# A change to a kernel

A Trainium2 kernel in raw Bass. Each change is traced through the code before it is run; then its result is given, and at the end why.

## The inputs

From the reference program:

~~~python
kernel_name = 'mk_conv_seq_d2_conv_nchw512_r2_c2f2f8'
_drawn_inputs = setup_inputs
def setup_inputs(seed: int=0):
    np.random.seed(seed)
    _w = jnp.asarray
    def _rec_inputs():
        import jax
        import jax.numpy as jnp
        _gk = jax.random.key(seed)
        x = -0.0002928 + 1 * jax.random.normal(jax.random.fold_in(_gk, 1), (8, 256, 32, 32), jnp.float32)
        return x
    x = _rec_inputs()
    def _L0_conv_setup():
        import jax, jax.numpy as jnp
        import numpy as np
        NUM_HEADS = 8
        NUM_GROUPS = 32
        EPS = 1e-05
        key = jax.random.key(seed)
        ks = jax.random.split(key, 7)
        B, C, Hs, Ws = (8, 256, 32, 32)
        x = jax.random.normal(ks[0], (B, C, Hs, Ws), jnp.float32)
        gn_w = 1.0 + 0.02 * jax.random.normal(ks[1], (C,), jnp.float32)
        gn_b = 0.02 * jax.random.normal(ks[2], (C,), jnp.float32)
        qkv_w = 0.02 * jax.random.normal(ks[3], (3 * C, C), jnp.float32)
        qkv_b = 0.02 * jax.random.normal(ks[4], (3 * C,), jnp.float32)
        proj_w = 0.02 * jax.random.normal(ks[5], (C, C), jnp.float32)
        proj_b = 0.02 * jax.random.normal(ks[6], (C,), jnp.float32)
        return {'x': x, 'gn_w': gn_w, 'gn_b': gn_b, 'qkv_w': qkv_w, 'qkv_b': qkv_b, 'proj_w': proj_w, 'proj_b': proj_b}
    _L0_conv_all = _L0_conv_setup()
    _L0_conv_in = {k: v for k, v in _L0_conv_all.items() if k in ('gn_w', 'gn_b', 'qkv_w', 'qkv_b', 'proj_w', 'proj_b')}
    del _L0_conv_all
    def _L1_conv_setup():
        import jax, jax.numpy as jnp
        import numpy as np
        key = jax.random.key(seed)
        k1, k2, k3, k4, k5 = jax.random.split(key, 5)
        B, C, H, W = (4, 256, 32, 32)
        Cq = C // 8
        x = jax.random.normal(k1, (B, C, H, W), dtype=jnp.float32)
        Wq = jax.random.normal(k2, (Cq, C), dtype=jnp.float32) * (1.0 / np.sqrt(C))
        Wk = jax.random.normal(k3, (Cq, C), dtype=jnp.float32) * (1.0 / np.sqrt(C))
        Wv = jax.random.normal(k4, (C, C), dtype=jnp.float32) * (1.0 / np.sqrt(C))
        gamma = jax.random.normal(k5, (1,), dtype=jnp.float32) * 0.1
        return {'x': x, 'Wq': Wq, 'Wk': Wk, 'Wv': Wv, 'gamma': gamma}
    _L1_conv_all = _L1_conv_setup()
    _L1_conv_in = {k: v for k, v in _L1_conv_all.items() if k in ('Wq', 'Wk', 'Wv', 'gamma')}
    del _L1_conv_all
    return {'x': x, 'L0_conv_gn_w': _L0_conv_in['gn_w'], 'L0_conv_gn_b': _L0_conv_in['gn_b'], 'L0_conv_qkv_w': _L0_conv_in['qkv_w'], 'L0_conv_qkv_b': _L0_conv_in['qkv_b'], 'L0_conv_proj_w': _L0_conv_in['proj_w'], 'L0_conv_proj_b': _L0_conv_in['proj_b'], 'L1_conv_Wq': _L1_conv_in['Wq'], 'L1_conv_Wk': _L1_conv_in['Wk'], 'L1_conv_Wv': _L1_conv_in['Wv'], 'L1_conv_gamma': _L1_conv_in['gamma']}
def setup_inputs(seed=0):
    import zlib
    import numpy as np
    out = dict(_drawn_inputs(seed))
    spreads = {}
    factors = {'L0_conv_gn_w': 8.0,
     'L0_conv_gn_b': 8.0,
     'L0_conv_qkv_w': 8.0,
     'L0_conv_qkv_b': 8.0,
     'L0_conv_proj_w': 7.49,
     'L0_conv_proj_b': 49.869}
    for name, (base, spread) in spreads.items():
        noise = np.random.default_rng([zlib.crc32(name.encode()), seed]).standard_normal(out[name].shape)
        drawn = base * np.exp(spread * noise) if base else spread * noise
        out[name] = jnp.asarray(drawn.astype(out[name].dtype))
    for name, factor in factors.items():
        out[name] = (out[name] * factor).astype(out[name].dtype)
    return out
~~~

## The kernel

This version passes the check below.

~~~python
from contextlib import ExitStack
import concourse.bass as bass
from concourse import mybir
F32 = mybir.dt.float32
F32R = mybir.dt.float32r
I32 = mybir.dt.int32
ACT = mybir.ActivationFunctionType
ALU = mybir.AluOpType
AX = mybir.AxisListType
P = 128
B, C, T = 8, 256, 1024
KT = C // P
HEADS, CH = 8, 32
GROUPS = 2
GH = HEADS // GROUPS
HALF = T // 2
SB = T // P
QUARTER = T // 4
EPS = 1e-5
NEWTON = 3
SCALE = float(CH) ** -0.25
HI_HI_LO = 3 * CH
ROWS = HI_HI_LO + 2
L0_UNITS, L1_UNITS = 64, 8
SLOTS = L0_UNITS + L1_UNITS
STACK_DMAS = 6 * GH
PRING = 6
L1_AT = 48
PIECES, PIECES1 = 4, 2
PIECE = HALF // PIECES
def spread(plan, start, end, entries):
    for i, e in enumerate(entries):
        plan[start + i * (end - start) // len(entries)].append(e)
def max_entries(g, c):
    return [("M", g, c, j, tb, h) for j in range(GH) for tb in range(4) for h in range(2)] + [("MC", g, c), ("T", g, c)]
def plan_of(kind):
    plan = [[] for _ in range(SLOTS)]
    before, after = kind != "first", kind in ("first", "steady")
    chunk = {(g, c): max_entries(g, c) for g in range(GROUPS) for c in range(2)}
    maxima1 = [("M1", tb, h) for tb in range(SB) for h in range(2)] + [("MC1",), ("T1",)]
    qk = [[("QK", t, g, n) if n < 2 else ("HL", t, g) for t in range(2) for n in range(3)] for g in range(GROUPS)]
    early = 16
    def sums(g, c, at):
        plan[at].append(("SUM", g, c))
        for p in range(PIECES):
            plan[at + 1 + p].append(("R", g, c, p))
    def sums1():
        for c in range(4):
            at = L1_AT + 4 + 2 * c
            plan[at].append(("SUM1", c))
            for p in range(PIECES1):
                plan[at + 1 + p].append(("R1", c, p))
    if kind == "prologue":
        plan[0] = [("BN", 0), ("BN", 1), ("AGG",), ("G1",), ("G2",), ("NORM",), ("H", 0), ("H", 1)]
        plan[1] = qk[0]
        plan[2] = [("VT", 0, q) for q in range(2)] + [("PB",)]
        plan[3] = chunk[0, 0][:-1]
        plan[4] = chunk[0, 1][:8]
        plan[5] = chunk[0, 0][-1:] + qk[1]
        plan[6] = chunk[0, 1][8:early]
        return plan
    if kind != "first":
        plan[0] += [("A", 3, 0), ("A", 3, 1)]
    if kind == "epilogue":
        sums(1, 1, 2)
        spread(plan, 7, 8, [("P", m, n) for n in range(2) for m in range(KT)])
        spread(plan, 8, 9, [("QK1", n) for n in range(2)] + [("VT1", q) for q in range(4)])
        spread(plan, 9, 10, maxima1)
        sums1()
        return plan
    if before:
        sums(1, 1, 2)
        spread(plan, 7, 13, [("P", m, n) for n in range(2) for m in range(KT)] + [("QK1", n) for n in range(2)])
        spread(plan, 28, 29, [("VT1", 0)])
        spread(plan, 33, 47, [("VT1", q) for q in range(1, 4)])
    spread(plan, 3, 7, [("VT", 1, q) for q in range(2)])
    if after:
        for at, e in ((10, ("BN", 0)), (12, ("BN", 1)), (14, ("AGG",)), (15, ("G1",)), (16, ("G2",)), (17, ("NORM",)),
                      (19, ("H", 0)), (20, ("H", 1))):
            plan[at].append(e)
        spread(plan, 24, 36, [e for e in qk[0] if e[0] == "QK"])
        spread(plan, 34, 38, [("HL", t, 0) for t in range(2)])
        spread(plan, 58, 64, qk[1][:3])
        spread(plan, 64, 70, qk[1][3:])
        spread(plan, 42, 43, [("VT", 0, 0)])
        spread(plan, 57, 58, [("VT", 0, 1)])
    for ci, n in enumerate((14, 30, 46)):
        for pair in range(2):
            plan[n + 1 + pair].append(("A", ci, pair))
    sums(0, 0, 18)
    sums(0, 1, 35)
    sums(1, 0, 50)
    if before:
        sums1()
    spread(plan, 0, 9, chunk[0, 1][early:])
    spread(plan, 9, 27, chunk[1, 0])
    if before:
        spread(plan, 21, 43, maxima1)
    spread(plan, 27, 46, chunk[1, 1])
    if after:
        spread(plan, 46, 62, chunk[0, 0])
        spread(plan, 63, 72, chunk[0, 1][:early])
    return plan
NO_BANK = ("MC", "MC1", "BN", "AGG", "NORM", "H", "HL", "A", "R", "R1")
SCALAR_USES = ("QK", "VT", "VT1", "SUM", "SUM1")
def attention(nc, x, qkv_wT, qkv_b, gn_w, gn_b, proj_wT, proj_b, wqT, wkT, wvT, gamma, ident_in, gavg_in, out):
    x_v = x.rearrange("b (k p) t -> b p k t", p=P)
    out_v = out.rearrange("b (k p) t -> b p k t", p=P)
    kinds = ("prologue", "first", "steady", "last", "epilogue")
    plans = {k: plan_of(k) for k in kinds}
    banks = {k: [e for slot in plans[k] for e in slot if e[0] not in NO_BANK] for k in kinds}
    place = {k: {e: i for i, e in enumerate(banks[k])} for k in kinds}
    users = {"w": lambda e: True, "a": lambda e: e[0] in SCALAR_USES, "d": lambda e: e[0] not in SCALAR_USES}
    size = {u: {k: sum(map(of, banks[k])) for k in kinds} for u, of in users.items()}
    turn = {k: {e: sum(map(users["a" if e[0] in SCALAR_USES else "d"], banks[k][:i + 1]))
                for i, e in enumerate(banks[k])} for k in kinds}
    def w_base(kind, b, user="w"):
        n = size[user]
        if kind == "prologue":
            return 0
        if kind == "first":
            return n["prologue"]
        steady = n["prologue"] + n["first"] - n["steady"]
        if kind == "epilogue":
            return steady + n["steady"] * (B - 1) + n["last"]
        return n["steady"] * b + steady
    with ExitStack() as ctx:
        def sb(name, shape, dt=F32):
            return ctx.enter_context(nc.sbuf_tensor(name, shape, dt))
        def sem(name):
            return ctx.enter_context(nc.semaphore(name))
        wqkv = sb("wqkv", [P, KT, 3 * C])
        wproj = sb("wproj", [P, KT, C])
        wqk1 = sb("wqk1", [P, KT, 2 * CH])
        wv1 = sb("wv1", [P, KT, C])
        qkvb = sb("qkvb", [P, 3 * KT])
        qkbs = sb("qkbs", [P, 4])
        gnw = sb("gnw", [P, KT])
        gnb = sb("gnb", [P, KT])
        projb = sb("projb", [P, KT])
        outb = sb("outb", [P, KT])
        gam = sb("gam", [P, 1])
        ident = sb("ident", [P, P])
        gavg = sb("gavg", [P, P])
        ones = sb("ones", [P, P])
        xa = sb("xa", [P, KT, T])
        h = sb("h", [P, KT, T])
        y = sb("y", [P, KT, T])
        part_hi = sb("part_hi", [P, 2, T], F32R)
        part_lo = sb("part_lo", [P, 2, T])
        qs = [sb(f"qs{g}", [P, GH, T], F32R) for g in range(GROUPS)]
        ks = [sb(f"ks{g}", [P, GH, T], F32R) for g in range(GROUPS)]
        qs1 = sb("l1_qs", [P, T], F32R)
        ks1 = sb("l1_ks", [P, T], F32R)
        vt = sb("vt", [P, SB, C])
        vt1 = sb("l1_vt", [P, SB, C])
        probs = sb("probs", [P, PRING, T])
        acc = sb("acc", [P, 2, 2, T])
        attn = sb("attn", [P, KT, T])
        raw1 = sb("raw1", [P, 4, KT, QUARTER])
        rec = sb("rec", [P, HALF])
        rec1 = sb("rec1", [P, 2, QUARTER])
        acc1 = acc[:, 1, 0, :]
        bst = sb("bst", [P, KT, 2, 6])
        mv = sb("mv", [P, KT, 2])
        mu = sb("mu", [P, KT])
        dev = sb("dev", [P, KT])
        dev2 = sb("dev2", [P, KT])
        vpd = sb("vpd", [P, KT])
        rstd = sb("rstd", [P, KT])
        var = sb("var", [P, KT])
        half = sb("half", [P, KT], I32)
        aff_a = sb("aff_a", [P, KT])
        mua = sb("mua", [P, KT])
        aff_b = sb("aff_b", [P, KT])
        carry = sb("carry", [P, 1])
        mpart = sb("mpart", [P, 16, 2])
        mcol = sb("mcol", [P, 16])
        mpart1 = sb("mpart_l1", [P, SB, 2])
        mcol1 = sb("mcol_l1", [P, SB])
        mrow = [[sb(f"mrow{g}{c}", [16, 2, P], F32R) for c in range(2)] for g in range(GROUPS)]
        mrow1 = sb("mrow1", [SB, 2, P], F32R)
        st = ctx.enter_context(nc.psum_tensor("st", [P, 2, T], F32))
        work = ctx.enter_context(nc.psum_tensor("work", [P, 3, HALF], F32))
        pv = ctx.enter_context(nc.psum_tensor("pv", [P, HALF], F32))
        s_norm_const = sem("s_norm_const")
        s_const = sem("s_const")
        s_ones = sem("s_ones")
        s_x = sem("s_x")
        s_y = sem("s_y")
        s_stats = sem("s_stats")
        s_rsqrt = sem("s_rsqrt")
        s_h = sem("s_h")
        s_w = sem("s_w")
        s_wd = sem("s_wd")
        s_wa = sem("s_wa")
        s_part = sem("s_part")
        s_scaled = sem("s_scaled")
        s_hi = sem("s_hi")
        s_hi1 = sem("s_hi1")
        s_stack = [sem(f"s_stack{g}") for g in range(GROUPS)]
        s_stack1 = sem("s_l1_stack")
        s_mc = [[sem(f"s_mc{g}{c}") for c in range(2)] for g in range(GROUPS)]
        s_mhi = [[sem(f"s_mhi{g}{c}") for c in range(2)] for g in range(GROUPS)]
        s_mrow = [[sem(f"s_mrow{g}{c}") for c in range(2)] for g in range(GROUPS)]
        s_mc1 = sem("s_mc1")
        s_mhi1 = sem("s_mhi1")
        s_mrow1 = sem("s_mrow1")
        s_st0 = sem("s_st0")
        s_st1 = sem("s_st1")
        s_exp0 = sem("s_exp0")
        s_exp1 = sem("s_exp1")
        s_pv0 = sem("s_pv0")
        s_pv1 = sem("s_pv1")
        s_copy0 = sem("s_copy0")
        s_copy1 = sem("s_copy1")
        s_add0 = sem("s_add0")
        s_addv = sem("s_addv")
        s_add1 = sem("s_add1")
        s_rec = sem("s_rec")
        s_norm = sem("s_norm")
        s_done1 = sem("s_done1")
        s_rec1 = sem("s_rec1")
        s_sc1 = sem("s_sc1")
        s_out = [sem(f"s_out{c}") for c in range(4)]
        ADDS0 = 12 * 4
        ADDS1 = 3 * 4
        L1_CHUNK = L1_AT // 16
        def wait_used(eng, e, kind, b):
            if e[0] in SCALAR_USES:
                eng.wait_ge(s_wa, w_base(kind, b, "a") + turn[kind][e])
            else:
                eng.wait_ge(s_wd, w_base(kind, b, "d") + turn[kind][e])
        def unit_use(n):
            if L1_AT <= n < L1_AT + L1_UNITS:
                return 1, n - L1_AT
            return 0, (n if n < L1_AT else n - L1_UNITS)
        def wait_unit_done(eng, sem0, sem1, n, b):
            layer, i = unit_use(n)
            if layer:
                eng.wait_ge(sem1, L1_UNITS * (b - 1) + i + 1)
            else:
                eng.wait_ge(sem0, L0_UNITS * b + i + 1)
        def wait_added(eng, i, b):
            ci, blk, pair = i // 16, i % 16 // 2, i % 2
            if blk == SB - 1:
                eng.wait_ge(s_addv, 8 * b + 2 * ci + pair + 1)
            else:
                eng.wait_ge(s_add0, ADDS0 * b + 12 * ci + 2 * (max(blk, 1) - 1) + pair + 1)
        def last_slot(ci):
            return 16 * ci + 15 + (L1_UNITS if ci >= L1_CHUNK else 0)
        def slots_of(kind):
            if kind == "prologue":
                return []
            if kind == "epilogue":
                return list(range(L1_AT, L1_AT + L1_UNITS))
            return [n for n in range(SLOTS) if kind != "first" or not L1_AT <= n < L1_AT + L1_UNITS]
        def stack_rows(eng, g, t):
            stack = (qs, ks)[t][g]
            hi, lo = part_hi[:, t, :].bitcast(F32), part_lo[:, t, :]
            for r, src in enumerate((hi, hi, lo) if t == 0 else (hi, lo, hi)):
                for j in range(GH):
                    eng.dma_start(stack[CH * r:CH * (r + 1), j, :].bitcast(F32),
                                  src[CH * j:CH * (j + 1), :]).then_inc(s_stack[g], 16)
        def run_steps(eng, step):
            step("prologue", -1)
            step("first", 0)
            with eng.Fori(1, B - 1) as b:
                step("steady", b)
            step("last", B - 1)
            step("epilogue", B)
        block = ctx.enter_context(nc.Block())
        @block.sync
        def _(sp):
            for k in range(KT):
                sp.dma_start(xa[:, k, :], x_v[0, :, k, :]).then_inc(s_x, 16)
            for dst, src in ((gavg[:, :], gavg_in), (gnw[:, :], gn_w), (gnb[:, :], gn_b), (qkvb[:, :], qkv_b)):
                sp.dma_start(dst, src).then_inc(s_norm_const, 16)
            for dst, src in ((wqkv[:, :, :], qkv_wT.rearrange("(k p) o -> p k o", p=P)),
                             (ident[:, :], ident_in),
                             (wproj[:, :, :], proj_wT.rearrange("(k p) o -> p k o", p=P)),
                             (wqk1[:, :, 0:CH], wqT.rearrange("(k p) o -> p k o", p=P)),
                             (wqk1[:, :, CH:2 * CH], wkT.rearrange("(k p) o -> p k o", p=P)),
                             (wv1[:, :, :], wvT.rearrange("(k p) o -> p k o", p=P)),
                             (projb[:, :], proj_b), (gam[:, :], gamma)):
                sp.dma_start(dst, src).then_inc(s_const, 16)
            for c in range(4):
                sp.sem_inc(s_out[c], 16)
            def max_rows(g, c, kind, b):
                wait_used(sp, ("T", g, c), kind, b)
                for part in range(2):
                    r = HI_HI_LO + part
                    for j in range(GH):
                        dst = qs[g][r:r + 1, j, c * HALF:(c + 1) * HALF].bitcast(F32).rearrange("o (t x) -> o t x", x=P)
                        sp.dma_start(dst, mrow[g][c][4 * j:4 * j + 4, part, :].bitcast(F32)).then_inc(s_mrow[g][c], 16)
            def step(kind, b):
                if kind == "prologue":
                    sp.wait_ge(s_part, 1)
                    stack_rows(sp, 0, 0)
                    max_rows(0, 0, kind, b)
                    return
                if kind != "epilogue":
                    sp.wait_ge(s_wd, w_base(kind, b, "d"))
                    sp.wait_ge(s_part, 4 * b + 4)
                    for t in range(2):
                        stack_rows(sp, 1, t)
                if kind in ("first", "steady"):
                    sp.wait_ge(s_h, KT * (b + 1))
                    for k in range(KT):
                        sp.dma_start(xa[:, k, :], x_v[b + 1, :, k, :]).then_inc(s_x, 16)
                if kind == "first":
                    sp.dma_start(y[:, :, :], x_v[0]).then_inc(s_y, 16)
                if kind != "epilogue":
                    max_rows(0, 1, kind, b)
                if kind == "epilogue" or kind == "last" or kind == "steady":
                    wait_used(sp, ("QK1", 1), kind, b)
                    hi, lo = h[:, 0, :], h[:, 1, :]
                    for stack, p0, rows in ((qs1, 0, (hi, hi, lo)), (ks1, CH, (hi, lo, hi))):
                        for r, src in enumerate(rows):
                            sp.dma_start(stack[CH * r:CH * (r + 1), :].bitcast(F32), src[p0:p0 + CH, :]).then_inc(s_stack1, 16)
                if kind != "epilogue":
                    max_rows(1, 0, kind, b)
                if kind in ("first", "steady"):
                    sp.wait_ge(s_part, 4 * b + 6)
                    for t in range(2):
                        stack_rows(sp, 0, t)
                if kind != "first":
                    wait_used(sp, ("T1",), kind, b)
                    for part in range(2):
                        r = HI_HI_LO + part
                        dst = qs1[r:r + 1, :].bitcast(F32).rearrange("o (t x) -> o t x", x=P)
                        sp.dma_start(dst, mrow1[:, part, :].bitcast(F32)).then_inc(s_mrow1, 16)
                if kind != "epilogue":
                    max_rows(1, 1, kind, b)
                if kind != "first":
                    for c in range(4):
                        sp.wait_ge(s_done1, 4 * PIECES1 * (b - 1) + PIECES1 * (c + 1))
                        sp.dma_start(out_v[b - 1, :, :, c * QUARTER:(c + 1) * QUARTER],
                                     raw1[:, c, :, :]).then_inc(s_out[c], 16)
                if kind in ("steady", "last"):
                    sp.dma_start(y[:, :, :], x_v[b]).then_inc(s_y, 16)
                if kind in ("first", "steady"):
                    max_rows(0, 0, kind, b)
            run_steps(sp, step)
            for c in range(4):
                sp.wait_ge(s_out[c], 16 * (B + 1))
        @block.tensor
        def _(pe):
            mm = nc.tensor.matmul
            def scores_by_key(n, kind, b):
                layer, i = unit_use(n)
                if kind == "epilogue" and n < L1_AT + 2:
                    pe.wait_ge(s_exp0, L0_UNITS * B)
                elif n >= 2:
                    before = n - 2
                    if kind == "first" and L1_AT <= before < L1_AT + L1_UNITS:
                        before -= L1_UNITS
                    wait_unit_done(pe, s_exp0, s_exp1, before, b)
                elif kind != "first":
                    pe.wait_ge(s_exp0, L0_UNITS * b - 1 + n)
                if layer:
                    c, part = i // 2, i % 2
                    if i == 0:
                        pe.wait_ge(s_mrow1, 32 * b)
                    for q in range(4):
                        s0 = (4 * part + q) * P
                        last = mm(st[:, n % 2, q * QUARTER:(q + 1) * QUARTER], ks1[0:ROWS, s0:s0 + P],
                                  qs1[0:ROWS, c * QUARTER:(c + 1) * QUARTER], start=True, stop=True)
                    last.then_inc(s_st1, 1)
                    return
                g, c, blk, pair = i // 32, i // 16 % 2, i % 16 // 2, i % 2
                if i % 16 == 0:
                    pe.wait_ge(s_mrow[g][c], 128 * b + 128)
                for j in (2 * pair, 2 * pair + 1):
                    last = mm(st[:, n % 2, (j % 2) * HALF:(j % 2 + 1) * HALF], ks[g][0:ROWS, j, blk * P:(blk + 1) * P],
                              qs[g][0:ROWS, j, c * HALF:(c + 1) * HALF], start=True, stop=True)
                last.then_inc(s_st0, 1)
            def product_l0(n, b):
                _, i = unit_use(n)
                g, blk = i // 32, i % 16 // 2
                wait_unit_done(pe, s_exp0, s_exp1, n, b)
                for j in range(GH):
                    last = mm(pv[CH * j:CH * (j + 1), :], vt[:, blk, g * P + CH * j:g * P + CH * (j + 1)],
                              probs[:, (n - 1 + j // 2) % PRING, (j % 2) * HALF:(j % 2 + 1) * HALF],
                              start=(blk == 0), stop=(blk == SB - 1), tile_position=(0, CH * j))
                last.then_inc(s_pv0, 1)
            def pv_free(ci, kind, b):
                if ci == L1_CHUNK and kind != "first":
                    pe.wait_ge(s_copy1, 4 * b)
                elif ci > 0 or kind != "first":
                    pe.wait_ge(s_copy0, 4 * b + ci)
            def product_l1(n, kind, b, between):
                _, i = unit_use(n)
                wait_unit_done(pe, s_exp0, s_exp1, n, b)
                if i == 0:
                    pe.wait_ge(s_copy0, 4 * B if kind == "epilogue" else 4 * b + L1_CHUNK)
                elif i % 2 == 0:
                    pe.wait_ge(s_copy1, 4 * (b - 1) + i // 2)
                for q in range(4):
                    for m in range(KT):
                        last = mm(pv[:, m * QUARTER:(m + 1) * QUARTER], vt1[:, 4 * (i % 2) + q, m * P:(m + 1) * P],
                                  probs[:, n % PRING, q * QUARTER:(q + 1) * QUARTER],
                                  start=(i % 2 == 0 and q == 0 and m == 0), stop=(i % 2 == 1 and q == 3),
                                  skip_group_check=True)
                    if q == 3:
                        last.then_inc(s_pv1, 1)
                    for e in between[q::4]:
                        fill_bank(e, kind, b)
            def fill_bank(e, kind, b):
                i = place[kind][e]
                if i >= 3:
                    wait_used(pe, banks[kind][i - 3], kind, b)
                elif kind != "prologue" and i == 0:
                    pe.wait_ge(s_wd, w_base(kind, b, "d"))
                    pe.wait_ge(s_wa, w_base(kind, b, "a"))
                bank = work[:, i % 3, :]
                what = e[0]
                if what == "M":
                    _, g, c, j, tb, half = e
                    if (j, tb, half) == (0, 0, 0) and c == 0:
                        pe.wait_ge(s_stack[g], 16 * STACK_DMAS * (b + (2 if g == 0 else 1)))
                    t0 = c * HALF + tb * P
                    last = mm(bank, qs[g][0:HI_HI_LO, j, t0:t0 + P], ks[g][0:HI_HI_LO, j, half * HALF:(half + 1) * HALF],
                              start=True, stop=True)
                elif what == "M1":
                    _, tb, half = e
                    if (tb, half) == (0, 0):
                        pe.wait_ge(s_stack1, 96 * b)
                    last = mm(bank, qs1[0:HI_HI_LO, tb * P:(tb + 1) * P], ks1[0:HI_HI_LO, half * HALF:(half + 1) * HALF],
                              start=True, stop=True)
                elif what == "T":
                    _, g, c = e
                    pe.wait_ge(s_mc[g][c], b + (2 if (g, c) == (0, 0) else 1))
                    last = nc.tensor.transpose(bank[0:16, 0:P], mcol[:, :], ident[:, :])
                elif what == "T1":
                    pe.wait_ge(s_mc1, b)
                    last = nc.tensor.transpose(bank[0:SB, 0:P], mcol1[:, :], ident[:, :])
                elif what == "SUM":
                    _, g, c = e
                    n_acc = (4 * (b - 1) if (g, c) == (1, 1) else 4 * b) + 2 * g + c + 1
                    pe.wait_ge(s_addv, 2 * n_acc)
                    for j in range(GH):
                        last = mm(bank[CH * j:CH * (j + 1), :], ones[:, 0:CH],
                                  acc[:, c, j // 2, (j % 2) * HALF:(j % 2 + 1) * HALF], start=True, stop=True,
                                  tile_position=(0, CH * j))
                elif what == "SUM1":
                    pe.wait_ge(s_add1, ADDS1 * (b - 1) + 3 * (e[1] + 1))
                    last = mm(bank[:, 0:QUARTER], ones[:, :], acc1[:, 0:QUARTER], start=True, stop=True)
                elif what == "P":
                    _, m, n = e
                    if (m, n) == (0, 0):
                        pe.wait_ge(s_norm, 4 * PIECES * b)
                    for k in range(KT):
                        last = mm(bank, wproj[:, k, m * P:(m + 1) * P], attn[:, k, n * HALF:(n + 1) * HALF],
                                  start=(k == 0), stop=(k == KT - 1))
                elif what == "QK1":
                    n = e[1]
                    wait_used(pe, ("P", KT - 1, n), kind, b)
                    for k in range(KT):
                        last = mm(bank[0:2 * CH, :], wqk1[:, k, :], y[:, k, n * HALF:(n + 1) * HALF],
                                  start=(k == 0), stop=(k == KT - 1))
                elif what == "VT1":
                    for s in range(2):
                        blk = 2 * e[1] + s
                        for k in range(KT):
                            last = mm(bank[:, s * C:(s + 1) * C], y[:, k, blk * P:(blk + 1) * P], wv1[:, k, :],
                                      start=(k == 0), stop=(k == KT - 1))
                elif what == "PB":
                    for m in range(KT):
                        for k in range(KT):
                            last = mm(bank[:, m:m + 1], wproj[:, k, m * P:(m + 1) * P], qkvb[:, 4 + k:5 + k],
                                      start=(k == 0), stop=(k == KT - 1))
                elif what == "G1":
                    if kind == "prologue":
                        pe.wait_ge(s_norm_const, 16 * 4)
                    pe.wait_ge(s_stats, 6 * (b + 1) + 1)
                    last = mm(bank[:, 0:KT], gavg[:, :], mv[:, :, 0], start=True, stop=True)
                elif what == "G2":
                    wait_used(pe, ("G1",), kind, b)
                    last = mm(bank[:, 0:KT], gavg[:, :], vpd[:, :], start=True, stop=True)
                elif what == "QK":
                    _, t, g, n = e
                    if (t, g, n) == (0, 0, 0):
                        pe.wait_ge(s_h, KT * (b + 2))
                        if kind == "prologue":
                            pe.wait_ge(s_const, 16 * 8)
                            pe.wait_ge(s_ones, 4)
                    col = t * C + g * P
                    for k in range(KT):
                        last = mm(bank, wqkv[:, k, col:col + P], h[:, k, n * HALF:(n + 1) * HALF],
                                  start=(k == 0), stop=(k == KT - 1))
                elif what == "VT":
                    _, g, q = e
                    for s in range(4):
                        blk = 4 * q + s
                        for k in range(KT):
                            last = mm(bank[:, s * P:(s + 1) * P], h[:, k, blk * P:(blk + 1) * P],
                                      wqkv[:, k, 2 * C + g * P:2 * C + (g + 1) * P], start=(k == 0), stop=(k == KT - 1))
                last.then_inc(s_w, 1)
            def step(kind, b):
                units = slots_of(kind)
                for n, entries in enumerate(plans[kind]):
                    entries = [e for e in entries if e[0] not in NO_BANK]
                    if n in units:
                        scores_by_key(n, kind, b)
                    if L1_AT + 2 <= n < L1_AT + 2 + L1_UNITS and n - 2 in units:
                        if n == L1_AT + 2:
                            wait_used(pe, ("VT1", 3), kind, b)
                        product_l1(n - 2, kind, b, entries)
                        continue
                    for e in entries:
                        fill_bank(e, kind, b)
                    if n == 1 and kind not in ("prologue", "first"):
                        product_l0(SLOTS - 1, b - 1)
                    elif n % 2 and n - 3 in units and unit_use(n - 2)[0] == 0:
                        ci = unit_use(n - 2)[1] // 16
                        if unit_use(n - 2)[1] % 16 == 1:
                            pv_free(ci, kind, b)
                            if ci == 2:
                                wait_used(pe, ("VT", 1, 1), kind, b)
                            elif ci == 0 and kind == "first":
                                wait_used(pe, ("VT", 0, 1), "prologue", b - 1)
                        product_l0(n - 2, b)
            run_steps(pe, step)
        @block.scalar
        def _(act):
            def exponentials(n, kind, b):
                layer, i = unit_use(n)
                if layer:
                    act.wait_ge(s_st1, L1_UNITS * (b - 1) + i + 1)
                else:
                    act.wait_ge(s_st0, L0_UNITS * b + i + 1)
                prev = n - PRING
                if kind == "first" and L1_AT <= prev < L1_AT + L1_UNITS:
                    prev -= -(-(prev - L1_AT + 1) // PRING) * PRING
                if kind == "epilogue" and n < L1_AT + PRING:
                    act.wait_ge(s_pv0, 32 * B)
                    act.wait_ge(s_addv, 8 * B)
                elif prev >= 0:
                    pl, pi = unit_use(prev)
                    if pl:
                        act.wait_ge(s_pv1, L1_UNITS * (b - 1) + pi + 1)
                        act.wait_ge(s_add1, ADDS1 * (b - 1) + 3 * (pi // 2) + 1)
                    else:
                        act.wait_ge(s_pv0, 32 * b + pi // 2 + 1)
                        wait_added(act, pi, b)
                elif kind != "first":
                    act.wait_ge(s_pv0, 32 * b + 1 + prev // 2)
                    wait_added(act, L0_UNITS + prev, b - 1)
                nc.scalar.activation(probs[:, n % PRING, :], st[:, n % 2, :], ACT.Exp).then_inc(s_exp1 if layer else s_exp0, 1)
            def use_bank(e, kind, b):
                i = place[kind][e]
                bank = work[:, i % 3, :]
                if e[0] == "QK" and e[3] == 0:
                    if kind == "prologue" and e == ("QK", 0, 0, 0):
                        act.wait_ge(s_scaled, 1)
                    if e[1] == 0 and e[2] == 1:
                        act.wait_ge(s_stack[0], 16 * STACK_DMAS * (b + 2))
                    elif e[1] == 0 and kind != "prologue":
                        act.wait_ge(s_stack[1], 16 * STACK_DMAS * (b + 1))
                elif e == ("VT", 1, 0) and kind != "first":
                    act.wait_ge(s_pv0, 32 * b)
                elif e[0] == "SUM":
                    n = (4 * (b - 1) if e[1:] == (1, 1) else 4 * b) + 2 * e[1] + e[2]
                    if kind != "first" or e[1:] != (0, 0):
                        act.wait_ge(s_norm, PIECES * n)
                elif e[0] == "SUM1":
                    if e[1] >= 2:
                        act.wait_ge(s_done1, PIECES1 * (4 * (b - 1) + e[1] - 1))
                act.wait_ge(s_w, w_base(kind, b) + i + 1)
                if e[0] == "SUM":
                    last = nc.scalar.copy(rec[:, :], bank)
                elif e[0] == "SUM1":
                    last = nc.scalar.copy(rec1[:, e[1] % 2, :], bank[:, 0:QUARTER])
                elif e[0] == "QK":
                    _, t, g, n = e
                    last = nc.scalar.activation(part_lo[:, t, n * HALF:(n + 1) * HALF], bank, ACT.Identity,
                                                bias=qkbs[:, 2 * t + g:2 * t + g + 1], scale=SCALE)
                elif e[0] == "VT":
                    _, g, q = e
                    last = nc.scalar.copy(vt[:, 4 * q:4 * q + 4, g * P:(g + 1) * P], bank.rearrange("p (s c) -> p s c", s=4))
                else:
                    last = nc.scalar.copy(vt1[:, 2 * e[1]:2 * e[1] + 2, :], bank.rearrange("p (s c) -> p s c", s=2))
                last.then_inc(s_wa, 1)
            def step(kind, b):
                units = slots_of(kind)
                for n, entries in enumerate(plans[kind]):
                    if n in units:
                        exponentials(n, kind, b)
                    for e in entries:
                        if e[0] in SCALAR_USES:
                            use_bank(e, kind, b)
                        elif e[0] == "H":
                            act.wait_ge(s_stats, 6 * (b + 2))
                            if e[1] == 0 and kind != "prologue":
                                act.wait_ge(s_w, w_base(kind, b) + place[kind][("VT", 1, 1)] + 1)
                                if kind != "first":
                                    act.wait_ge(s_stack1, 96 * b)
                            nc.scalar.activation(h[:, e[1], :], xa[:, e[1], :], ACT.Identity, bias=aff_b[:, e[1]:e[1] + 1],
                                                 scale=aff_a[:, e[1]:e[1] + 1]).then_inc(s_h, 1)
                    if kind == "prologue":
                        if n == 1:
                            act.wait_ge(s_part, 2)
                            stack_rows(act, 0, 1)
                        continue
                    if L1_AT + 2 <= n < L1_AT + 2 + L1_UNITS and n % 2 and n - 2 in units:
                        c = (n - L1_AT - 3) // 2
                        act.wait_ge(s_pv1, L1_UNITS * (b - 1) + 2 * c + 2)
                        act.wait_ge(s_out[c], 16 * b)
                        nc.scalar.copy(raw1[:, c, :, :], pv[:, :].rearrange("p (m t) -> p m t", m=KT)).then_inc(s_copy1, 1)
                    ci = 3 if n == 1 and kind != "first" else {last_slot(c) + 2: c for c in range(3)}.get(n, -1)
                    if ci >= 0 and (kind != "epilogue" or ci == 3):
                        bb = b - 1 if ci == 3 else b
                        act.wait_ge(s_pv0, 32 * bb + 8 * (ci + 1))
                        if ci == 0 and kind != "first":
                            act.wait_ge(s_w, w_base(kind, b) + place[kind][("P", KT - 1, 1)] + 1)
                        nc.scalar.copy(attn[:, ci // 2, (ci % 2) * HALF:(ci % 2 + 1) * HALF], pv[:, :]).then_inc(s_copy0, 1)
            run_steps(act, step)
        @block.gpsimd
        def _(pool):
            pool.memset(ones[:, :], 1.0).then_inc(s_ones, 1)
            def step(kind, b):
                if kind == "prologue":
                    return
                base = w_base(kind, b)
                for n in slots_of(kind):
                    layer, i = unit_use(n)
                    if layer:
                        c = i // 2
                        if i % 2 == 0:
                            continue
                        pool.wait_ge(s_exp1, L1_UNITS * (b - 1) + i + 1)
                        if c:
                            pool.wait_ge(s_w, base + place[kind][("SUM1", c - 1)] + 1)
                        a0 = ADDS1 * (b - 1) + 3 * c
                        pool.tensor_tensor(acc1, probs[:, (n - 1) % PRING, :], probs[:, n % PRING, :],
                                           ALU.add).then_inc(s_add1, 1)
                        pool.wait_ge(s_add1, a0 + 1)
                        pool.tensor_tensor(acc1[:, 0:HALF], acc1[:, 0:HALF], acc1[:, HALF:T], ALU.add).then_inc(s_add1, 1)
                        pool.wait_ge(s_add1, a0 + 2)
                        pool.tensor_tensor(acc1[:, 0:QUARTER], acc1[:, 0:QUARTER], acc1[:, QUARTER:HALF],
                                           ALU.add).then_inc(s_add1, 1)
                        continue
                    ci, blk, pair = i // 16, i % 16 // 2, i % 2
                    if blk in (0, SB - 1):
                        continue
                    pool.wait_ge(s_exp0, L0_UNITS * b + i + 1)
                    if blk == 1 and pair == 0:
                        if ci == 0 and kind != "first":
                            pool.wait_ge(s_w, base)
                        elif ci == 1 and kind != "first":
                            pool.wait_ge(s_w, base + place[kind][("SUM", 1, 1)] + 1)
                        elif ci == 3 and kind != "first":
                            pool.wait_ge(s_w, base + place[kind][("SUM1", 3)] + 1)
                        elif ci >= 2:
                            pool.wait_ge(s_w, base + place[kind][("SUM", 0, ci - 2)] + 1)
                    a = acc[:, ci % 2, pair, :]
                    if blk > 1:
                        wait_added(pool, i - 2, b)
                    first = probs[:, (n - 2) % PRING, :] if blk == 1 else a
                    pool.tensor_tensor(a, first, probs[:, n % PRING, :], ALU.add).then_inc(s_add0, 1)
            run_steps(pool, step)
        @block.vector
        def _(dve):
            def use_bank(e, kind, b):
                base = w_base(kind, b)
                i = place[kind][e]
                if e[0] == "M" and e[3:] == (0, 0, 0):
                    g, c = e[1:3]
                    if g == c == 0 and kind != "prologue":
                        dve.wait_ge(s_mc[1][1], b + 1)
                    elif (g, c) == (0, 1):
                        dve.wait_ge(s_mc[0][0], b + 2)
                    elif g:
                        dve.wait_ge(s_mc[g - 1 + c][1 - c], b + 1)
                dve.wait_ge(s_w, base + i + 1)
                bank = work[:, i % 3, :]
                what = e[0]
                if what == "M":
                    _, g, c, j, tb, half = e
                    last = dve.reduce_max(mpart[:, 4 * j + tb, half:half + 1], bank, AX.X)
                elif what == "M1":
                    _, tb, half = e
                    last = dve.reduce_max(mpart1[:, tb, half:half + 1], bank, AX.X)
                elif what in ("T", "T1"):
                    if what == "T":
                        _, g, c = e
                        ahead = 1 if (g, c) == (0, 0) else 0
                        rows, src, done, hi_done, n = (mrow[g][c], bank[0:16, 0:P], s_mrow[g][c], s_mhi[g][c], b + ahead)
                        if kind not in ("prologue", "first") or (kind == "first" and ahead):
                            dve.wait_ge(done, 128 * n)
                    else:
                        rows, src, hi_done, n = mrow1, bank[0:SB, 0:P], s_mhi1, b - 1
                    dve.tensor_scalar(rows[:, 0, :], src, -1.0, None, ALU.mult).then_inc(hi_done, 1)
                    dve.wait_ge(hi_done, n + 1)
                    last = dve.scalar_tensor_tensor(rows[:, 1, :], src, -1.0, rows[:, 0, :].bitcast(F32),
                                                    ALU.mult, ALU.subtract)
                elif what == "P":
                    _, m, n = e
                    if (m, n) == (0, 0):
                        dve.wait_ge(s_y, 16 * b)
                    yy = y[:, m, n * HALF:(n + 1) * HALF]
                    last = dve.scalar_tensor_tensor(yy, bank, outb[:, m:m + 1], yy, ALU.add, ALU.add)
                elif what == "QK1":
                    n = e[1]
                    src = bank[0:2 * CH, :]
                    hi = h[0:2 * CH, 0, n * HALF:(n + 1) * HALF]
                    dve.tensor_copy(hi.bitcast(F32R), src).then_inc(s_hi1, 1)
                    dve.wait_ge(s_hi1, 2 * (b - 1) + n + 1)
                    last = dve.tensor_tensor(h[0:2 * CH, 1, n * HALF:(n + 1) * HALF].bitcast(F32R), src, hi, ALU.subtract)
                elif what == "PB":
                    dve.wait_ge(s_const, 16 * 8)
                    last = dve.tensor_tensor(outb[:, :], bank[:, 0:KT], projb[:, :], ALU.add)
                elif what == "G1":
                    n = 6 * (b + 1)
                    dve.tensor_copy(mu[:, :], bank[:, 0:KT])
                    dve.tensor_tensor(dev[:, :], mv[:, :, 0], bank[:, 0:KT], ALU.subtract).then_inc(s_stats, 1)
                    dve.wait_ge(s_stats, n + 2)
                    dve.tensor_tensor(dev2[:, :], dev[:, :], dev[:, :], ALU.mult).then_inc(s_stats, 1)
                    dve.wait_ge(s_stats, n + 3)
                    last = dve.tensor_tensor(vpd[:, :], dev2[:, :], mv[:, :, 1], ALU.add)
                elif what == "G2":
                    last = dve.tensor_scalar(var[:, :], bank[:, 0:KT], EPS, None, ALU.add)
                last.then_inc(s_wd, 1)
            def normalize(kind, b):
                base = w_base(kind, b)
                n = 6 * (b + 1)
                wait_used(dve, ("G2",), kind, b)
                k = (2 + 3 * NEWTON) * (b + 1)
                dve.tensor_scalar(half[:, :], var[:, :].bitcast(I32), 1, None, ALU.logical_shift_right).then_inc(s_rsqrt, 1)
                dve.wait_ge(s_rsqrt, k + 1)
                dve.tensor_scalar(rstd[:, :].bitcast(I32), half[:, :], -1.0, float(0x5F3759DF), ALU.mult,
                                  ALU.add).then_inc(s_rsqrt, 1)
                for i in range(NEWTON):
                    dve.wait_ge(s_rsqrt, k + 2 + 3 * i)
                    dve.scalar_tensor_tensor(dev[:, :], rstd[:, :], -0.5, rstd[:, :], ALU.mult, ALU.mult).then_inc(s_rsqrt, 1)
                    dve.wait_ge(s_rsqrt, k + 3 + 3 * i)
                    dve.tensor_tensor(dev2[:, :], dev[:, :], var[:, :], ALU.mult).then_inc(s_rsqrt, 1)
                    dve.wait_ge(s_rsqrt, k + 4 + 3 * i)
                    dve.scalar_tensor_tensor(rstd[:, :], dev2[:, :], 1.5, rstd[:, :], ALU.add, ALU.mult).then_inc(s_rsqrt, 1)
                dve.wait_ge(s_rsqrt, k + 2 + 3 * NEWTON)
                dve.tensor_tensor(aff_a[:, :], rstd[:, :], gnw[:, :], ALU.mult).then_inc(s_stats, 1)
                dve.wait_ge(s_stats, n + 4)
                dve.tensor_tensor(mua[:, :], mu[:, :], aff_a[:, :], ALU.mult).then_inc(s_stats, 1)
                dve.wait_ge(s_stats, n + 5)
                dve.tensor_tensor(aff_b[:, :], gnb[:, :], mua[:, :], ALU.subtract).then_inc(s_stats, 1)
                dve.wait_ge(s_stats, n + 6)
            def own_step(e, kind, b):
                if e[0] == "HL":
                    _, t, g = e
                    k = 4 * (b + 1) + 2 * g + t
                    wait_used(dve, ("QK", t, g, 1), kind, b)
                    if g == 0 and kind != "prologue":
                        dve.wait_ge(s_st0, L0_UNITS * b + 32)
                    dve.tensor_copy(part_hi[:, t, :], part_lo[:, t, :]).then_inc(s_hi, 1)
                    dve.wait_ge(s_hi, k + 1)
                    dve.tensor_tensor(part_lo[:, t, :].bitcast(F32R), part_lo[:, t, :], part_hi[:, t, :].bitcast(F32),
                                      ALU.subtract).then_inc(s_part, 1)
                elif e[0] == "R":
                    _, g, c, p = e
                    n = (4 * (b - 1) if (g, c) == (1, 1) else 4 * b) + 2 * g + c
                    if p == 0:
                        wait_used(dve, ("SUM", g, c), kind, b)
                        dve.wait_ge(s_copy0, n + 1)
                    r = rec[:, p * PIECE:(p + 1) * PIECE]
                    dve.reciprocal(r, r).then_inc(s_rec, 1)
                    dve.wait_ge(s_rec, PIECES * n + p + 1)
                    a = attn[:, g, c * HALF + p * PIECE:c * HALF + (p + 1) * PIECE]
                    dve.tensor_tensor(a, a, r, ALU.mult).then_inc(s_norm, 1)
                elif e[0] == "R1":
                    _, c, p = e
                    n = PIECES1 * (4 * (b - 1) + c) + p
                    if p == 0:
                        wait_used(dve, ("SUM1", c), kind, b)
                        dve.wait_ge(s_copy1, 4 * (b - 1) + c + 1)
                    r = rec1[:, c % 2, p * PIECE:(p + 1) * PIECE]
                    dve.reciprocal(r, r).then_inc(s_rec1, 1)
                    dve.wait_ge(s_rec1, n + 1)
                    a = raw1[:, c, :, p * PIECE:(p + 1) * PIECE]
                    for m in range(KT):
                        dve.scalar_tensor_tensor(a[:, m, :], a[:, m, :], gam[:, 0:1], r, ALU.mult, ALU.mult).then_inc(s_sc1, 1)
                    dve.wait_ge(s_sc1, 2 * n + 2)
                    t0 = c * QUARTER + p * PIECE
                    dve.tensor_tensor(a, a, y[:, :, t0:t0 + PIECE], ALU.add).then_inc(s_done1, 1)
                elif e[0] == "BN":
                    k = e[1]
                    if k == 0:
                        dve.wait_ge(s_x, 32 * (b + 2))
                    for n in range(2):
                        s = dve.bn_stats(bst[:, k, n, :], xa[:, k, n * HALF:(n + 1) * HALF])
                    s.then_inc(s_bn, 1)
                elif e[0] == "AGG":
                    dve.wait_ge(s_bn, KT * (b + 2))
                    dve.memset(carry[:, :], 0.0)
                    dve.bn_aggr(mv[:, 0, :], bst[:, 0, :, :])
                    dve.bn_aggr(mv[:, 1, :], bst[:, 1, :, :]).then_inc(s_stats, 1)
                elif e[0] == "NORM":
                    normalize(kind, b)
                elif e[0] == "A":
                    _, ci, pair = e
                    bb = b - 1 if ci == 3 else b
                    i = 16 * ci + 14 + pair
                    dve.wait_ge(s_exp0, L0_UNITS * bb + i + 1)
                    wait_added(dve, i - 2, bb)
                    n = last_slot(ci) - 1 + pair
                    a = acc[:, ci % 2, pair, :]
                    dve.tensor_tensor(a, a, probs[:, n % PRING, :], ALU.add).then_inc(s_addv, 1)
                elif e[0] == "MC":
                    _, g, c = e
                    wait_used(dve, ("M", g, c, GH - 1, 3, 1), kind, b)
                    dve.tensor_tensor(mcol[:, :], mpart[:, :, 0], mpart[:, :, 1], ALU.max).then_inc(s_mc[g][c], 1)
                else:
                    wait_used(dve, ("M1", SB - 1, 1), kind, b)
                    dve.tensor_tensor(mcol1[:, :], mpart1[:, :, 0], mpart1[:, :, 1], ALU.max).then_inc(s_mc1, 1)
            def step(kind, b):
                for entries in plans[kind]:
                    for e in entries:
                        if e[0] == "H":
                            continue
                        if e[0] in NO_BANK:
                            own_step(e, kind, b)
                        elif e[0] not in SCALAR_USES:
                            use_bank(e, kind, b)
            s_bn = sem("s_bn")
            for rows in (ks[0][HI_HI_LO:ROWS, :, :], ks[1][HI_HI_LO:ROWS, :, :], ks1[HI_HI_LO:ROWS, :]):
                dve.memset(rows.bitcast(F32), 1.0).then_inc(s_ones, 1)
            dve.wait_ge(s_norm_const, 16 * 4)
            dve.tensor_scalar(qkbs[:, :], qkvb[:, 0:4], SCALE, None, ALU.mult).then_inc(s_scaled, 1)
            run_steps(dve, step)
def kernel(x, L0_conv_gn_w, L0_conv_gn_b, L0_conv_qkv_w, L0_conv_qkv_b, L0_conv_proj_w, L0_conv_proj_b,
           L1_conv_Wq, L1_conv_Wk, L1_conv_Wv, L1_conv_gamma):
    import numpy as np
    import concourse.bacc as bacc
    from concourse.bass_utils import run_bass_kernel_spmd
    def columns(v):
        return np.ascontiguousarray(np.asarray(v).reshape(-1, P).T)
    def parts_first(w):
        w = np.asarray(w)
        return np.swapaxes(w.reshape(HEADS, 3, CH, -1), 0, 1).reshape(3 * C, -1)
    x = np.asarray(x)
    group = np.arange(P) // (C // 32)
    arrays = {
        "x": np.ascontiguousarray(x.reshape(B, C, T)),
        "qkv_wT": np.ascontiguousarray(parts_first(L0_conv_qkv_w).T),
        "qkv_b": columns(parts_first(L0_conv_qkv_b).reshape(-1)),
        "gn_w": columns(L0_conv_gn_w),
        "gn_b": columns(L0_conv_gn_b),
        "proj_wT": np.ascontiguousarray(np.asarray(L0_conv_proj_w).T),
        "proj_b": columns(L0_conv_proj_b),
        "wqT": np.ascontiguousarray(np.asarray(L1_conv_Wq).T),
        "wkT": np.ascontiguousarray(np.asarray(L1_conv_Wk).T),
        "wvT": np.ascontiguousarray(np.asarray(L1_conv_Wv).T),
        "gamma": np.ascontiguousarray(np.broadcast_to(np.asarray(L1_conv_gamma).reshape(1, 1), (P, 1))),
        "ident": np.eye(P, dtype=np.float32),
        "gavg": ((group[:, None] == group[None, :]) / (C // 32)).astype(np.float32),
    }
    nc = bacc.Bacc("TRN2", target_bir_lowering=False, num_devices=1)
    args = [nc.dram_tensor(f"in_{k}", a.shape, mybir.dt.from_np(a.dtype), kind="ExternalInput").ap()
            for k, a in arrays.items()]
    out = nc.dram_tensor("out_0", (B, C, T), F32, kind="ExternalOutput").ap()
    attention(nc, *args, out)
    r = run_bass_kernel_spmd(nc, [{f"in_{k}": a for k, a in arrays.items()}], core_ids=[0])
    return r.results[0]["out_0"].reshape(x.shape)
~~~

## The check

Each version is built for the chip and then run in the instruction-level simulator with its race detector on. The run must end, and the outputs must be finite and agree with the reference within bounds. A version can fail by a data race, a semaphore race, a deadlock, NaN or inf, wrong values, a read of memory that it has not written, or a refusal by the build. The simulator fills memory that was never written with NaN and refuses most reads of bytes that still belong to an earlier tile. The race detector takes semaphore waits and drains, with what follows from them, as order. Queue order serves between TensorE's matmuls and transposes, except in the row-tile case below; on another engine it does not order a compute instruction's write after an earlier compute instruction's read, whatever the distance. It also counts as data races, when nothing orders them, two engines on one PSUM bank and 32-partition quadrant, reads included; two matmuls from different row tiles of one tiling mode into one bank and quadrant; and two Pool instructions in which different Q7 cores both read or both write the same 16 partitions, the cores being counted from each operand's start partition. A wait on an engine's compute instruction covers its earlier compute instructions. Most reads of SBUF or PSUM bytes last written under another tensor's name are refused, padding included.

## Change 1, to the kernel above

~~~diff
--- before.py
+++ after.py
@@ -54,18 +54,16 @@
         plan[0] = [("BN", 0), ("BN", 1), ("AGG",), ("G1",), ("G2",), ("NORM",), ("H", 0), ("H", 1)]
         plan[1] = qk[0]
         plan[2] = [("VT", 0, q) for q in range(2)] + [("PB",)]
-        plan[3] = chunk[0, 0][:-1]
-        plan[4] = chunk[0, 1][:8]
-        plan[5] = chunk[0, 0][-1:] + qk[1]
-        plan[6] = chunk[0, 1][8:early]
+        spread(plan, 3, 13, chunk[0, 0])
+        spread(plan, 4, 12, qk[1])
+        plan[13] += chunk[0, 1][:early]
         return plan
     if kind != "first":
         plan[0] += [("A", 3, 0), ("A", 3, 1)]
     if kind == "epilogue":
-        sums(1, 1, 2)
-        spread(plan, 7, 8, [("P", m, n) for n in range(2) for m in range(KT)])
-        spread(plan, 8, 9, [("QK1", n) for n in range(2)] + [("VT1", q) for q in range(4)])
-        spread(plan, 9, 10, maxima1)
+        plan[2] += [("P", m, 0) for m in range(KT)] + [("QK1", 0), ("VT1", 0), ("VT1", 1)]
+        sums(1, 1, 3)
+        plan[8] += [("P", m, 1) for m in range(KT)] + [("QK1", 1), ("VT1", 2), ("VT1", 3)] + maxima1
         sums1()
         return plan
     if before:
@@ -448,8 +446,8 @@
                     last = mm(bank[:, 0:QUARTER], ones[:, :], acc1[:, 0:QUARTER], start=True, stop=True)
                 elif what == "P":
                     _, m, n = e
-                    if (m, n) == (0, 0):
-                        pe.wait_ge(s_norm, 4 * PIECES * b)
+                    if m == 0:
+                        pe.wait_ge(s_norm, PIECES * (4 * b - 1 + n))
                     for k in range(KT):
                         last = mm(bank, wproj[:, k, m * P:(m + 1) * P], attn[:, k, n * HALF:(n + 1) * HALF],
                                   start=(k == 0), stop=(k == KT - 1))
@@ -618,7 +616,8 @@
             run_steps(act, step)
         @block.gpsimd
         def _(pool):
-            pool.memset(ones[:, :], 1.0).then_inc(s_ones, 1)
+            for rows in (ones[:, :], *(k[HI_HI_LO:ROWS, :, :].bitcast(F32) for k in ks), ks1[HI_HI_LO:ROWS, :].bitcast(F32)):
+                pool.memset(rows, 1.0).then_inc(s_ones, 1)
             def step(kind, b):
                 if kind == "prologue":
                     return
@@ -822,8 +821,6 @@
                         elif e[0] not in SCALAR_USES:
                             use_bank(e, kind, b)
             s_bn = sem("s_bn")
-            for rows in (ks[0][HI_HI_LO:ROWS, :, :], ks[1][HI_HI_LO:ROWS, :, :], ks1[HI_HI_LO:ROWS, :]):
-                dve.memset(rows.bitcast(F32), 1.0).then_inc(s_ones, 1)
             dve.wait_ge(s_norm_const, 16 * 4)
             dve.tensor_scalar(qkbs[:, :], qkvb[:, 0:4], SCALE, None, ALU.mult).then_inc(s_scaled, 1)
             run_steps(dve, step)
~~~

### Trace

1. Hunks in order.
- Prologue plan: `chunk[0, 0]` is spread over slots 3–12, `qk[1]` over slots 4–11, and `chunk[0, 1][:early]` goes to slot 13. Touches `work` bank order, `mpart`, `mcol`, `part_lo`, `part_hi`, `s_mc`, `s_hi`, `s_part`, `s_stack`.
- Epilogue plan: P(m,0), QK1 0, VT1 0 and VT1 1 go to slot 2; `sums(1, 1, 3)`; P(m,1), QK1 1, VT1 2, VT1 3 and `maxima1` go to slot 8. Touches `attn`, `y`, `h`, `vt1`, `rec`, `s_norm`.
- PE "P": waits on `s_norm` at each `m == 0`, for `PIECES * (4*b - 1 + n)`.
- Pool: four memsets (`ones`, `ks[0]`, `ks[1]` and `ks1` rows 96:98), each +1 on `s_ones`.
- DVE: its three memsets are removed.

2. Prologue slots, with b = -1. `chunk[0,0]` has 34 entries, and entry i lands at 3 + i*10//34. Slot 3 holds i = 0–3. Slot 12 holds i = 31 (last M), 32 (MC) and 33 (T). `qk[1]` has 6 entries at 4 + i*8//6: slots 4, 5, 6, 8, 9, 10. So QK(0,1,0) is at 4, QK(0,1,1) at 5, HL(0,1) at 6, QK(1,1,0) at 8, QK(1,1,1) at 9 and HL(1,1) at 10. `chunk[0,1][:16]` is at slot 13, and "first" continues from `[early:]`, so no entry is lost.

3. Does QK of group 1 overwrite `part_lo` while the group-0 stack DMAs read it? ACT waits on `s_stack[0] >= 16*24*(b+2) = 384` at QK(0,1,0), which is all 24 DMAs: 12 from SP after `s_part >= 1` and 12 from ACT after slot 1. Neither set needs anything from slot 4 or later. HL(0,1) writes `part_hi` after `wait_used` on QK(0,1,1), which ACT issues behind that wait. HL(t,1) has k = 2+t and waits `s_hi >= 3, 4`, the running count after HL(0,0) and HL(1,0). `s_part` ends the prologue at 4, which is what SP's `s_part >= 4*0+4` needs.

4. `mpart` and `mcol`. MC(0,0) waits for M(0,0,3,3,1), which comes just before it in slot 12. PE's T(0,0) waits `s_mc[0][0] >= b+2 = 1`. DVE's first M(0,1) waits `s_mc[0][0] >= 1` before rewriting `mpart`, so MC's read is covered. MC(0,1) in "first" rewrites `mcol` after DVE has waited on `s_w` for T(0,0), so the transpose has finished. On deadlock: bank waits go to entry i-3 in plan order, and each consumer walks the same order. T(0,0)'s DVE use skips the `done` wait in the prologue. No cycle forms.

5. The prologue-to-first handover. SP waits `s_wd >= w_base("first", 0, "d")`, the count of all DVE bank uses in the prologue. The last of these are M(0,1) at slot 13, after HL(1,1) in DVE order, and those counts are computed from the plan. PE's i == 0 entry waits for both full counts before restarting at bank 0.

6. The new `s_norm` value in steady trips. For b = 1, n = 0 it waits 12 and for n = 1 it waits 16. "first" runs `sums` (0,0), (0,1) and (1,0), giving 12 increments. Batch 0's R(1,1,p) brings the count to 16 in slots 3–6 of step 1. P(m,0) reads `attn[:, k, 0:512]`, chunks (0,0) and (1,0), which are increments 1–4 and 9–12, so 12 covers them. P(m,1) needs (1,1), which is 16. For b = 7 the values are 108 and 112; for the epilogue (b = 8), 124 and 128. The attn rewrite at ci = 0 still waits `s_w` for P(1,1).

7. Epilogue bank list: P00 (0), P10 (1), QK1 0 (2), VT1 0 (3), VT1 1 (4), SUM11 (5), P01 (6), P11 (7), QK1 1 (8), VT1 2 (9), VT1 3 (10), then M1. At slot 1, PE runs `product_l0(71, 7)`, and ACT copies `pv` to `attn[:, 1, 512:1024]`. Could that copy collide with P(·,0)'s read? P(·,0) reads columns 0:512 only, so the bytes are disjoint. P00 at i = 0 waits for all of "last"'s `s_wd` and `s_wa`, then for `s_norm >= 124`, already reached by R(1,0,3) at slot 54 of "last".

8. `y`. DVE's P(0,0) waits `s_y >= 128`: one load in "first", six in steady and one in "last", 8 × 16. That load follows `s_done1` of all four c, so R1's reads of `y` are done. QK1 0 waits for P(1,0) used, an increment that covers P(0,0) on DVE. VT1 0 and VT1 1 read blocks 0–3, `y` columns 0:512, and PE issues them after that wait. VT1 2 and VT1 3 read columns 512:1024 after QK1 1's wait on P(1,1). Both halves are ordered.

9. QK1 0 writes `h[0:64]` at slot 2. The last PE reads of `h` are VT(1,·) in "last", and DVE's `s_w` wait covers them. The `last` stack DMAs that read `h` are covered by M1's `s_stack1 >= 96*7` on PE, which precedes P00's `s_w` increment. The `s_hi1` waits are 15 and 16, in order n = 0, 1. SP reads `h` only after QK1 1 is used.

10. `vt1` is rewritten by ACT at slot 2. Its readers are the `product_l1` matmuls of "last", earlier on PE than VT1 0's `s_w` increment. The Trainium skill, "TensorE: Matmul & The Clock Gate", states that matmuls complete in program order, so ACT's wait on `s_w` covers them.

11. SUM11 at slot 3. PE waits `s_addv >= 2*(28+4) = 64`, which A(3,0) and A(3,1) reach at DVE slot 0, needing only `s_exp0` and `s_add0` from "last". ACT waits `s_norm >= 4*31 = 124` before rewriting `rec`. R(1,1,0) at slot 4 waits for SUM11 used and `s_copy0 >= 32`, from ACT slot 1. P01 waits for VT1 0 used (i-3) and `s_norm >= 128`, which R at slots 4–7 give without needing slot 8. QK1 1 reuses bank 2 after SUM11 is used. No cycle appears, and `product_l1` still waits for VT1 3.

12. Pool memsets. All targets are SBUF, fp32 views under the tensors' own names. The start partition is `HI_HI_LO = 96`, a quadrant boundary, with 2 partitions. `s_ones` still gets four increments, now from one engine, and PE waits for the full 4 at QK(0,0,0), before any score or SUM matmul. The stack DMAs write rows 0:96 of `ks`, disjoint from 96:98.

13. The neighbours on Pool. The four memsets are issued back to back with no wait between them. The check counts as a race two Pool instructions in which different Q7 cores write the same 16 partitions, with cores counted from each operand's start partition. `ones[:, :]` starts at 0, so partitions 96–111 are its seventh group, core 6. `ks[0][96:98]` starts at 96, so those partitions are its first group, core 0. Core 6 and core 0 therefore both write in group 96–111. The Trainium skill, "GPSIMD Engine Reference", states that consecutive Pool instructions are no barrier between cores and that a semaphore wait is required. No `wait_ge(s_ones, 1)` or drain stands between the first memset and the second. The rule as worded speaks of the same 16 partitions, not of the same bytes, so the different tensors do not exempt the pair. The three `ks` memsets all use core 0 and do not conflict with each other. The first pair does conflict.

14. Weighing. The replanned prologue and epilogue close on their waits, and the new `s_norm` counts match. The one fault is step 13: `ones` and `ks[0][96:98]` written by different Q7 cores in partitions 96–111 with no order. It arises at the first two Pool instructions on every schedule, ahead of anything else. The remaining doubt is whether the rule needs overlapping bytes. The forecast is a data race.

Verdict before the run: it fails with a data race (chance of passing: 17 in 100).

### Result

The version failed with a data race.

~~~text
RaceCondition: Serialization hazard (Pool instruction with Q7 core 6 writing SBUF partitions 96-111 then Pool instruction with Q7 core 0 writing SBUF partitions 96-111): the earlier instruction is Pool instruction #5 and engine Pool is only synchronized with Pool instructions through #4 when the current instruction issues; two Q7 cores both reading, or both writing, the same 16 SBUF partitions at the same time can corrupt data and hang the Pool engine (seen on trn2 hardware). Make the Pool engine wait for the earlier instruction's completion before it issues the current one.
Earlier instruction:
I-5393 :  PL Memset out=[dt.float32@ones_set:[[128, 128], [1, 128]]] mode=Const constant=1065353216  update:S[s_ones]++1
Current instruction:
I-5394 :  PL Memset out=[dt.float32@ks0_set+393216:[[4096, 2], [1, 4096]]] mode=Const constant=1065353216  update:S[s_ones]++1
~~~

## Trying a fix

Step 13 found this fault: Pool instruction #5 (I-5393) is the memset of `ones`, core 6 on partitions 96-111; I-5394 is the `ks0` memset, core 0 there. A repair must make Pool wait for `s_ones` to reach 1 between them. The three later memsets all use core 0.

~~~diff
--- before.py
+++ after.py
@@ -617,5 +617,7 @@
         @block.gpsimd
         def _(pool):
-            for rows in (ones[:, :], *(k[HI_HI_LO:ROWS, :, :].bitcast(F32) for k in ks), ks1[HI_HI_LO:ROWS, :].bitcast(F32)):
+            pool.memset(ones[:, :], 1.0).then_inc(s_ones, 1)
+            pool.wait_ge(s_ones, 1)
+            for rows in (*(k[HI_HI_LO:ROWS, :, :].bitcast(F32) for k in ks), ks1[HI_HI_LO:ROWS, :].bitcast(F32)):
                 pool.memset(rows, 1.0).then_inc(s_ones, 1)
             def step(kind, b):
~~~

The wait completes the `ones` memset before core 0 starts on `ks0`. `s_ones` still ends at 4, and its later increments follow the wait. Pool's first `tensor_tensor` waits on `s_exp0`, which follows PE's wait for `s_ones` at 4, so the row memsets are ordered before it too. The wait cannot deadlock. The remaining risk is a second fault in the replanned prologue or epilogue that this early stop hid; their waits close when traced. Chance of passing: 88 in 100.

The patched version passed the check.

The patched version passed, so one wait after the memset of `ones` is enough order for the check; it was not run on a chip. The patch cures the fault and keeps all four memsets on Pool. It gives up only the overlap of the memset of `ones` with the three row memsets. The three row memsets stay without waits between them, as all of them use core 0. The fix text says that a repair must make Pool wait there, but that is too strict. Leaving the row memsets on VectorE, as the passing kernel did, would also remove the pair, though it would undo that part of the change.

## Why change 1 failed

The rule comes from the check: two Pool instructions in which different Q7 cores both read or both write the same 16 partitions need an order between them, the cores being counted from each operand's start partition. The bytes may differ; the shared group of partitions decides.

In the passing kernel Pool's only memset was that of `ones`, and the `ks` rows were set by VectorE, so no such pair stood there. The message reports corruption and a Pool hang seen on trn2 hardware, so harm on a chip is likely.

The trace in hindsight. The forecast before the first run was right, and step 13 decided it. The result settles step 14's doubt: overlapping bytes are not needed. Step 13 stretches the page that it cites: the page asks for the wait where a Pool instruction reads partitions that a different core wrote in the one before it. For two writes the rule is the check's. Step 12's legality of a Pool operand starting at partition 96 rested on no cited rule; the patched version builds with it. That version keeps the replanned prologue and epilogue and the new `s_norm` wait, and they passed together, in the simulator only.

To carry over. When instructions are moved onto Pool, work out for each pair with no order between them, neighbours or not, which Q7 core, counted from each operand's start partition, reads and which writes each group of 16 partitions. Where two different cores both read or both write one group, even in different tensors, check that Pool waits for the earlier instruction before it issues the later one. A wait on that instruction's semaphore serves, and so does a wait on a later compute instruction of Pool or a drain between the two.
